# A change to a kernel

A Trainium2 kernel in raw Bass. Each change is traced through the code before it is run; then its result is given, and at the end why.

## The inputs

From the reference program:

~~~python
kernel_name = 'mk_hybrid_d2_jaxref_r8_ea5b22'
~~~

The reference program's inputs, by name, type and shape:

~~~text
L0_attn_a_hidden_states: float32 [2, 1024, 128]
L0_attn_a_attention_mask: float32 [4, 128]
L0_attn_a_rel_embeddings: float32 [64, 128]
L0_attn_a_Wq: float32 [128, 128]
L0_attn_a_bq: float32 [128]
L0_attn_a_Wk: float32 [128, 128]
L0_attn_a_bk: float32 [128]
L0_attn_a_Wv: float32 [128, 128]
L0_attn_a_bv: float32 [128]
L0_attn_a_Wo: float32 [128, 128]
L0_attn_a_bo: float32 [128]
L0_attn_a_ln_scale: float32 [128]
L0_attn_a_ln_bias: float32 [128]
L0_attn_b_Wz: float32 [128, 128]
L0_attn_b_bz: float32 [128]
L0_attn_b_Wx: float32 [128, 128]
L0_attn_b_bx: float32 [128]
L0_attn_b_WB: float32 [128, 16]
L0_attn_b_bB: float32 [16]
L0_attn_b_WC: float32 [128, 16]
L0_attn_b_bC: float32 [16]
L0_attn_b_Wdt: float32 [128, 128]
L0_attn_b_bdt: float32 [128]
L0_attn_b_A_log: float32 [128, 16]
L0_attn_b_Wout: float32 [128, 128]
L0_attn_b_bout: float32 [128]
L0_ffn_wqkv: float32 [2, 128, 1536]
L0_ffn_q_scale: float32 [2, 64]
L0_ffn_k_scale: float32 [2, 64]
L0_ffn_wo: float32 [2, 512, 128]
L0_ffn_ln_g: float32 [2, 128]
L0_ffn_ln_b: float32 [2, 128]
L0_ffn_w1: float32 [2, 128, 682]
L0_ffn_b1: float32 [2, 682]
L0_ffn_w2: float32 [2, 341, 128]
L0_ffn_b2: float32 [2, 128]
L1_attn_a_Wq: float32 [128, 256]
L1_attn_a_Wk: float32 [128, 256]
L1_attn_a_Wv: float32 [128, 256]
L1_attn_a_Wo: float32 [256, 128]
L1_attn_a_lambda_q1: float32 [16, 8]
L1_attn_a_lambda_k1: float32 [16, 8]
L1_attn_a_lambda_q2: float32 [16, 8]
L1_attn_a_lambda_k2: float32 [16, 8]
L1_attn_a_rms_scale: float32 [16]
L1_attn_b_w_qkv: float32 [6, 128, 384]
L1_attn_b_w_out: float32 [6, 128, 128]
L1_attn_b_b_out: float32 [6, 128]
L1_attn_b_gamma: float32 [6, 128]
L1_attn_b_beta: float32 [6, 128]
L1_ffn_w_gate: int32 [384, 128]
L1_ffn_w_up: int32 [384, 128]
L1_ffn_w_down: int32 [128, 384]
~~~

## The kernel

This version passes the check below. Parts that the changes do not touch are left out, as marked.

~~~python
import math
from contextlib import ExitStack, contextmanager
import numpy as np
import concourse.bass as bass
from concourse import mybir
F32 = mybir.dt.float32
BF16 = mybir.dt.bfloat16
I32 = mybir.dt.int32
ALU = mybir.AluOpType
ACT = mybir.ActivationFunctionType
AX = mybir.AxisListType
P = 128
D = 128
TOK = 2048
NT = TOK // P
NCH = TOK // 512
class Stage:
    def __init__(self, nc, tag):
        self.nc, self.tag, self.stack, self.sems = nc, tag, ExitStack(), []
    def sb(self, name, shape, dt=F32):
        return self.stack.enter_context(self.nc.sbuf_tensor(f"{self.tag}_{name}", shape, dt))
    def ps(self, name, shape, dt=F32):
        return self.stack.enter_context(self.nc.psum_tensor(f"{self.tag}_{name}", shape, dt))
    def sem(self, name):
        s = self.nc.alloc_semaphore(name=f"{self.tag}_{name}")
        self.sems.append(s)
        return s
# ... lines 28 to 31 left out
    st = Stage(nc, tag)
# ... lines 33 to 37 left out
class Norm:
    def __init__(self, st, x, out, eps, tag=""):
# ... lines 40 to 46 left out
    def apply(self, eng, t, normed):
        eng.tensor_scalar(self.out[:, t, :], self.x[:, t, :], self.mean[:, t:t + 1], self.rstd[:, t:t + 1],
                          ALU.subtract, ALU.mult).then_inc(normed, 1)
    def vector(self, dve):
# ... lines 51 to 58 left out
        dve.tensor_scalar(mean[:], mean[:], 0.5, None, ALU.mult).then_inc(moments, 1)
        dve.tensor_tensor(diff[:], diff[:], diff[:], ALU.mult).then_inc(moments, 1)
        dve.tensor_scalar(ssq[:], ssq[:], 1.0 / D, self.eps, ALU.mult, ALU.add).then_inc(moments, 1)
        dve.wait_ge(moments, 6)
        dve.scalar_tensor_tensor(ssq[:], diff[:], 0.25, ssq[:], ALU.mult, ALU.add).then_inc(moments, 1)
# ... lines 64 to 79 left out
def layer_norm(nc, st, x, out, eps, tag=""):
# ... lines 81 to 91 left out
def norm_and_turn(nc, st, x, xn, xT, eps, ident, pt, load, affine=None, affine_loaded=None):
    norm = Norm(st, x, xn, eps)
    turned, kept = st.sem("nt_turned"), st.sem("nt_kept")
    with nc.Block() as block:
# ... lines 96 to 114 left out
        def _(act):
# ... lines 116 to 118 left out
            for c in range(NCH):
                act.wait_ge(turned, c + 1)
                dst = xT[:, c * 512:(c + 1) * 512]
                if affine is None:
                    act.activation(dst, pt[:, c % 2, :], ACT.Copy).then_inc(kept, 1)
                else:
                    act.activation(dst, pt[:, c % 2, :], ACT.Identity, bias=affine[:, 1:2],
                                   scale=affine[:, 0:1]).then_inc(kept, 1)
HEADS = 16
HD = D // HEADS
SEQ = 1024
BATCH = TOK // SEQ
QT = SEQ // P
# ... lines 132 to 181 left out
def attn_a_prepare(nc, x, d, cst, xn, vh, qh, kh, kf, tab, win, inv_scale):
    ident = cst["ident"]
    with stage(nc, "ap") as st:
# ... lines 185 to 200 left out
        far = st.sb("far", [2 * HEADS, 2, TOK])
# ... lines 202 to 221 left out
        def load(sp):
# ... lines 223 to 226 left out
            sp.dma_start(bkrow[:], d["L0_attn_a_bk"].rearrange("(o n) -> o n", o=1).to_broadcast([P, D])).then_inc(loaded, 16)
            sp.dma_start(bvrow[:], d["L0_attn_a_bv"].rearrange("(o n) -> o n", o=1).to_broadcast([P, D])).then_inc(loaded, 16)
# ... lines 229 to 233 left out
        with nc.Block() as block:
            @block.sync
            def _(sp):
                n = 0
                sp.wait_ge(filled, 3)
                for slot in range(2):
                    for side in range(2):
                        flat = win[slot, side].rearrange("t (p c) -> p t c", p=P)
# ... lines 242 to 252 left out
                for side, order in ((0, K_PARTS), (1, Q_PARTS)):
                    for r, part in enumerate(order):
                        for b in range(BATCH):
                            dst = tab[b * HEADS:(b + 1) * HEADS, r * HD:(r + 1) * HD, side * (P + 1):(side + 1) * (P + 1)]
                            sp.dma_start(dst, tparts[:, side, part, :]).then_inc(stored, 16)
# ... lines 258 to 280 left out
            def _(pe):
# ... lines 282 to 284 left out
                for side in range(2):
                    mm = pe.matmul(banks[:, 1 + side, 0:P + 3], posk[:], sel[:, side, :], start=True, stop=True)
# ... lines 287 to 310 left out
            def _(dve):
# ... lines 312 to 315 left out
                dve.tensor_scalar(table[:, 1, :], banks[:, 2, 0:P + 3], inv_scale, None, ALU.mult).then_inc(table_ready, 1)
                dve.wait_ge(table_ready, 2)
                for i in range(4):
                    dve.tensor_scalar(far_w[:, i // 2, i % 2, :], head_of[:], table[:, i // 2, P + 1 + i % 2:P + 2 + i % 2], None,
                                      ALU.mult).then_inc(farw_ready, 1)
# ... lines 321 to 327 left out
                for c in range(NCH):
                    cs = slice(c * 512, (c + 1) * 512)
                    dve.wait_ge(copied, 2 * c + 1)
                    dve.tensor_scalar(val[:, 0, cs], banks[:, 3, :], bq[:, 0:1], inv_scale, ALU.add, ALU.mult).then_inc(evac, 1)
# ... lines 332 to 336 left out
                for c in range(NCH):
                    dve.wait_ge(v_mm, c + 1)
                    b, k0 = 4 * c // QT, 4 * c % QT
                    dst = vh[:, k0:k0 + 4, b * HEADS:(b + 1) * HEADS, :].rearrange("p t g e -> p t (g e)")
                    src = banks[:, 5, :].rearrange("p (t n) -> p t n", t=4)
                    bv = bvrow[:].rearrange("p (o n) -> p o n", o=1).to_broadcast([P, 4, D])
                    dve.tensor_tensor(dst, src, bv, ALU.add).then_inc(v_ready, 1)
# ... lines 344 to 346 left out
                for c in range(NCH):
                    for i in range(2):
                        dve.wait_ge(far_mm, 2 * c + i + 1)
                        dve.tensor_copy(far[:, i, c * 512:(c + 1) * 512], banks[0:2 * HEADS, 6 + i, :]).then_inc(far_ready, 1)
                dve.wait_ge(fhigh, 1)
                dve.tensor_tensor(far_rest[:], far[:], far_parts[:, :, 0, :], ALU.subtract).then_inc(step, 1)
# ... lines 353 to 355 left out
            def _(act):
                act.wait_ge(evac, 8)
                for i in range(2):
                    act.activation(parts[:, i, 0, :], val[:, i, :], ACT.Copy).then_inc(high_done, 1)
                for i in range(2):
                    act.wait_ge(step, i + 1)
                    act.activation(parts[:, i, 1, :], rest[:, i, :], ACT.Copy).then_inc(mid_done, 1)
                act.wait_ge(far_ready, 2 * NCH)
                act.activation(far_parts[:, :, 0, :], far[:], ACT.Copy).then_inc(fhigh, 1)
                act.wait_ge(step, 3)
                act.activation(far_parts[:, :, 1, :], far_rest[:], ACT.Copy).then_inc(fmid, 1)
# ... lines 367 to 374 left out
def since(eng, sem, value):
    if not isinstance(value, int) or value > 0:
        eng.wait_ge(sem, value)
def attn_a_heads(nc, cst, ctx, vh, qh, kh, kf, tab, win):
    ident = cst["ident"]
    G = BATCH * HEADS
    NSTEP = 2 * QT
    PAIRS = QT // 2
    with stage(nc, "ah") as st:
        q_s = st.sb("q", [KROWS, 2, SEQ], BF16)
        kp_s = st.sb("kp", [KROWS, 2, SEQ], BF16)
# ... lines 386 to 391 stand in the diff
        probT = st.sb("probT", [P, 2, QT, P])
        v_s = st.sb("v", [P, 2, QT, VCOLS])
        outT = st.sb("outT", [P, 2, P])
        gather = st.sb("gather", [P, HD])
        negmax = st.sb("negmax", [P, 2])
        rowsum = st.sb("rowsum", [P, 2, QT])
        rinv = st.sb("rinv", [P, 2, QT])
        masks = st.sb("masks", [P, 2, P])
        scores = st.ps("scores", [P, 2, 2, 512])
        turned = st.ps("turned", [P, QT, P])
        BW = 2 * (P + 1)
        shared = st.ps("shared", [P, 2, 512])
        outp = shared[:, 0, BW:BW + P]
        ctxp = shared[:, 1, BW:BW + QT * HD].rearrange("p (t e) -> p t e", t=QT)
        mask_loaded = st.sem("mask_loaded")
# ... lines 407 to 413 stand in the diff
        v_clear, v_placed = st.sem("v_clear"), st.sem("v_placed")
        pv_done, out_kept, gathered = st.sem("pv_done"), st.sem("out_kept"), st.sem("gathered")
        rinv_ready, ctx_kept = st.sem("rinv_ready"), st.sem("ctx_kept")
        def passes(eng, run):
            run(0, True, False)
            with eng.Fori(1, G // 2 - 1) as i:
                run(i, False, False)
            run(G // 2 - 1, False, True)
        with nc.Block() as block:
            @block.sync
            def _(sp):
                def load_head(g, par):
                    sp.dma_start(q_s[:, par, :], qh[g]).then_inc(ops_loaded[par], 16)
                    for side, k_s in enumerate((kp_s, km_s)):
                        sp.dma_start(k_s[0:STACK, par, :], kh[g]).then_inc(ops_loaded[par], 16)
                        sp.dma_start(k_s[STACK:KROWS, par, :], kf[side, g]).then_inc(ops_loaded[par], 16)
                    sp.dma_start(tb_s[:, par, :], tab[g]).then_inc(ops_loaded[par], 16)
# ... lines 431 to 437 stand in the diff
                        sp.wait_ge(win_stored, 64 * g + 32 * (half + 1))
                        for side, buf in ((1, pwin), (0, cwin)):
                            src = win[par, side][:, 0:2 * P * P].rearrange("t (p c) -> p t c", p=P)
                            sp.dma_start(buf[:, par, tiles, :], src[:, tiles, :]).then_inc(win_loaded[par][half], 16)
                def run(i, first, last):
                    for par in range(1 if last else 2):
                        g1 = 2 * i + par + 1
                        since(sp, window_added, QT * (g1 - 1))
                        load_head(g1, 1 - par)
                        window_trip(g1, 1 - par)
                sp.dma_start(masks[:, 0, :], cst["mask_c"]).then_inc(mask_loaded, 16)
                sp.dma_start(masks[:, 1, :], cst["mask_p"]).then_inc(mask_loaded, 16)
                sp.dma_start(gather[:], cst["gather8"]).then_inc(mask_loaded, 16)
# ... lines 451 to 454 left out
            def _(pe):
                def band_tiles(pair, par):
                    for k in range(2):
                        ts = slice((2 * pair + k) * P, (2 * pair + k + 1) * P)
                        pe.matmul(shared[:, k, 0:P + 1], q_s[0:STACK, par, ts], tb_s[:, par, 0:P + 1], start=True,
                                  stop=True)
                        mm = pe.matmul(shared[:, k, P + 1:BW], kp_s[0:STACK, par, ts], tb_s[:, par, P + 1:BW],
                                       start=True, stop=True)
                    mm.then_inc(band_mm, 1)
# ... lines 464 to 487 left out
                def turn(n, s):
                    pe.wait_ge(probs_ready, n + 1)
                    since(pe, kept_a, n)
                    since(pe, kept_v, n)
# ... lines 492 to 494 left out
                def times_v(n, s, g):
# ... lines 496 to 499 left out
                    since(pe, out_kept, n)
# ... lines 501 to 505 left out
                def add_parts(n, s, g):
                    pe.wait_ge(out_kept, n + 1)
                    if s % QT == 0:
                        since(pe, ctx_kept, g)
                    pe.matmul(ctxp[:, s % QT, :], outT[:, s % 2, :], gather[:], start=True,
                              stop=True).then_inc(gathered, 1)
                def run(i, first, last):
                    for s in range(NSTEP):
                        n, par, t = NSTEP * i + s, s // QT, s % QT
                        more = not (last and par == 1)
                        if t in (0, PAIRS - 1):
                            pe.wait_ge(win_loaded[par][t // (PAIRS - 1)], 32 * (i + 1))
                        if not (first and s < 2):
# ... lines 519 to 525 stand in the diff
                            add_parts(*back(i, s, 3, NSTEP))
                        if not (first and s < 1):
                            turn(n - 1, s - 1)
                        if more and t < PAIRS:
                            if t == 0:
                                pe.wait_ge(ops_loaded[1 - par], 96 * (i + 1 + par))
                            if not (first and s < 2):
                                pe.wait_ge(out_kept, n - 1)
                            if t == 2:
                                since(pe, ctx_kept, 2 * i + par)
                            band_tiles(t, 1 - par)
# ... lines 537 to 545 stand in the diff
                turn(QT * G - 1, NSTEP - 1)
                add_parts(*back(G // 2, 0, 2, NSTEP))
                times_v(*back(G // 2, 0, 1, NSTEP))
# ... lines 549 to 562 stand in the diff
                    dve.tensor_copy(outT[:, s % 2, :], outp).then_inc(out_kept, 1)
                def keep_ctx(g, par):
                    dve.wait_ge(probs_ready, QT * (g + 1))
                    dve.reciprocal(rinv[:, par, :], rowsum[:, par, :]).then_inc(rinv_ready, 1)
                    dve.wait_ge(rinv_ready, g + 1)
                    dve.wait_ge(gathered, QT * (g + 1))
                    over = rinv[:, par, :].rearrange("p (t e) -> p t e", e=1).to_broadcast([P, QT, HD])
                    dve.tensor_tensor(ctx[:, :, g, :], ctxp[:], over, ALU.mult).then_inc(ctx_kept, 1)
                def keep_turned(n, s):
                    dve.wait_ge(probs_turned, n + 1)
                    since(dve, pv_done, n - 1)
                    dve.tensor_copy(probT[:, s % 2, QT // 2:QT, :], turned[:, QT // 2:QT, :]).then_inc(kept_v, 1)
                def run(i, first, last):
                    for s in range(NSTEP):
                        n, par, t = NSTEP * i + s, s // QT, s % QT
                        if t % PAIRS == 0:
                            dve.wait_ge(win_loaded[par][t // PAIRS], 32 * (i + 1))
# ... lines 580 to 583 left out
                        dve.tensor_tensor(row[:, lo:hi], row[:, lo:hi], cwin[:, par, t, off:off + hi - lo],
                                          ALU.add).then_inc(window_added, 1)
                        dve.wait_ge(window_added, n + 1)
                        dve.tensor_reduce(negmax[:, s % 2:s % 2 + 1], row, AX.X, ALU.max, negate=True).then_inc(max_ready, 1)
                        if not (first and s < 2):
                            keep_out(n - 2, s)
                        if t == 2 and not (first and par == 0):
# ... lines 591 to 603 stand in the diff
                keep_turned(n - 1, NSTEP - 1)
                keep_out(n - 1, NSTEP - 1)
                keep_ctx(G - 1, 1)
            @block.scalar
            def _(act):
                def keep_turned(n, s):
# ... lines 610 to 620 stand in the diff
                        if s % QT == 0 and not first:
                            act.wait_ge(rinv_ready, 2 * i + s // QT - 1)
# ... lines 623 to 628 stand in the diff
            def _(pool):
# ... lines 630 to 637 stand in the diff
    with stage(nc, "af") as st:
        wo = st.sb("wo", [D, D])
        rows = st.sb("rows", [P, 3, D])
        ctxT = st.sb("ctxT", [D, 2, P])
        y = st.sb("y", [P, NT, D])
        z = st.sb("z", [P, NT, D])
        banks = st.ps("banks", [P, 4, 512])
# ... lines 645 to 648 left out
        with nc.Block() as block:
            @block.sync
            def _(sp):
                sp.dma_start(wo[:], d["L0_attn_a_Wo"]).then_inc(loaded, 16)
                for i, name in enumerate(("bo", "ln_scale", "ln_bias")):
                    src = d["L0_attn_a_" + name].rearrange("(o n) -> o n", o=1).to_broadcast([P, D])
# ... lines 655 to 670 left out
            def _(act):
                for t in range(NT):
# ... lines 673 to 675 left out
                    act.activation(ctxT[:, t % 2, :], banks[:, t % 2, 0:P], ACT.Copy).then_inc(kept, 1)
# ... lines 677 to 686 left out
        with nc.Block() as block:
            @block.vector
            def _(dve):
                for t in range(NT):
                    dve.tensor_tensor(z[:, t, :], z[:, t, :], rows[:, 1, :], ALU.mult).then_inc(scaled, 1)
# ... lines 692 to 699 left out
FF_HD = 64
# ... lines 701 to 705 left out
NEG = -1e30
def ffn_constants():
    f4 = np.float32
    half = np.arange(0, FF_HD, 2, dtype=f4)
    inv_freq = (f4(1.0) / np.power(f4(10000.0), half / f4(FF_HD))).astype(f4)
    t = np.arange(SEQ, dtype=f4)
    freqs = t[:, None] * inv_freq[None, :]
    base = ((half + f4(0.4 * FF_HD)) / f4(1.4 * FF_HD)).astype(f4)
# ... lines 714 to 723 left out
    mask = np.where(np.stack([allowed, first], axis=1), 0.0, NEG).astype(f4)
# ... lines 725 to 727 left out
    return {"rot": np.ascontiguousarray(rot), "local_mask": mask, "shift": shift}
# ... lines 729 to 740 left out
def row_of(ap, n):
    return ap.rearrange("(o n) -> o n", o=1).to_broadcast([n, ap.shape[0]])
# ... lines 743 to 752 left out
def ffn_qkv(nc, u, d, cst, layer, tag, qT, kT, v_own, v_prev):
    ident = cst["ident"]
    QK = (2, FF_HEADS, FF_HD)
    with stage(nc, tag) as st:
# ... lines 757 to 775 left out
        with nc.Block() as block:
            @block.sync
            def _(sp):
                sp.dma_start(w[:], d["L0_ffn_wqkv"][layer]).then_inc(loaded, 16)
                sp.dma_start(srow[:, 0, :], d["L0_ffn_q_scale"][bass.ts(layer, 1), :].to_broadcast([P, FF_HD])).then_inc(loaded, 16)
                sp.dma_start(srow[:, 1, :], d["L0_ffn_k_scale"][bass.ts(layer, 1), :].to_broadcast([P, FF_HD])).then_inc(loaded, 16)
# ... lines 782 to 791 left out
            def _(pe):
                def turn_h(c):
                    since(pe, h_kept, 2 * c)
# ... lines 795 to 797 left out
                def turn(t):
                    pe.wait_ge(k_scaled, t + 1)
                    pe.wait_ge(q_scaled, t + 1)
                    since(pe, kept, 2 * t)
# ... lines 802 to 809 left out
                for t in range(NT):
# ... lines 811 to 813 left out
                    since(pe, products, 3 * (t - 1))
                    since(pe, squared, t - 1)
# ... lines 816 to 818 left out
                    since(pe, v_kept, t)
# ... lines 820 to 827 left out
            def _(act):
                def keep(t):
                    act.wait_ge(turned, t + 1)
                    for i, (buf, pad) in enumerate(((qT, 0), (kT, FF_WIN))):
                        src = tp[:, i, :].rearrange("p (c n) -> p c n", c=FF_PAIRS)
                        act.activation(buf[:, :, pad + t * P:pad + (t + 1) * P], src, ACT.Copy).then_inc(kept, 1)
                def keep_h(c):
                    act.wait_ge(h_turned, c + 1)
                    act.activation(hT[0:64, c * 512:(c + 1) * 512], hp[0:64, :], ACT.Copy).then_inc(h_kept, 1)
                    n = 512 if (c + 1) * 512 % SEQ else 511
                    act.activation(hT[64:P, c * 512 + 1:c * 512 + 1 + n], hp[64:P, 0:n], ACT.Copy).then_inc(h_kept, 1)
                act.wait_ge(filled, 4)
                keep_h(0)
                for t in range(NT + 3):
                    if t < NT:
                        act.wait_ge(qk_done, t + 1)
                        since(act, summed, t - 1)
# ... lines 845 to 848 left out
                    if t < NT:
                        act.wait_ge(v_done, t + 1)
                        act.activation(v_own[:, t, :, 0:FF_HD], vp[:].rearrange("p (h e) -> p h e", h=FF_HEADS),
                                       ACT.Copy).then_inc(v_kept, 1)
# ... lines 853 to 857 left out
            def _(dve):
                dve.wait_ge(loaded, 64)
                half = FF_HD // 2
                for i in range(2):
                    cosrow = srow[:, i, :].rearrange("p (o e) -> p o e", o=1).to_broadcast([P, QT, FF_HD])
                    dve.tensor_tensor(rot[:, i, 0], rot[:, i, 0], cosrow, ALU.mult).then_inc(table_ready, 1)
                    for a, b in ((0, half), (half, 0)):
                        sinrow = srow[:, i, b:b + half].rearrange("p (o e) -> p o e", o=1).to_broadcast([P, QT, half])
                        dve.tensor_tensor(rot[:, i, 1, :, a:a + half], rot[:, i, 1, :, a:a + half], sinrow,
                                          ALU.mult).then_inc(table_ready, 1)
                dve.wait_ge(table_ready, 6)
                def times_cos(t):
                    dve.wait_ge(squared, t + 1)
                    since(dve, turned, t - 3)
                    src = qk[:, t % 2].rearrange("p i (h e) -> p i h e", e=FF_HD)
                    cosb = rot[:, :, 0, t % QT, :].rearrange("p i (o e) -> p i o e", o=1).to_broadcast([P, *QK])
                    dve.tensor_tensor(tc[:, t % 4], src, cosb, ALU.mult).then_inc(products, 1)
                def times_sin(t):
                    since(dve, rotated, 2 * (t - 1))
                    src = qk[:, t % 2].rearrange("p i (h e) -> p i h e", e=FF_HD)
                    for a, b in ((0, half), (half, 0)):
                        sinb = rot[:, :, 1, t % QT, a:a + half].rearrange("p i (o e) -> p i o e", o=1)
                        dve.tensor_tensor(ts_[:, t % 2, :, :, a:a + half], src[:, :, :, b:b + half],
                                          sinb.to_broadcast([P, 2, FF_HEADS, half]), ALU.mult).then_inc(products, 1)
                def clip(t):
                    dve.wait_ge(rooted, t + 1)
                    since(dve, q_scaled, t - 1)
                    since(dve, k_scaled, t - 1)
                    dve.tensor_scalar(rn[:, t % 2], norm[:, t % 2], 1e-12, None, ALU.max).then_inc(clipped, 1)
                for t in range(NT + 1):
# ... lines 888 to 896 left out
                    if t < NT:
                        since(dve, clipped, t - 1)
                        dve.tensor_reduce(norm[:, t % 2], sq[:, t % 2], AX.X, ALU.add).then_inc(summed, 1)
                    if t >= 1:
# ... lines 901 to 903 left out
                        rnb = rn[:, r % 2, 1, :].rearrange("p (h o) -> p h o", o=1).to_broadcast([P, FF_HEADS, FF_HD])
                        dve.tensor_tensor(tc[:, r % 4, 1], tc[:, r % 4, 1], rnb, ALU.mult).then_inc(k_scaled, 1)
            @block.gpsimd
            def _(pool):
# ... lines 908 to 913 left out
                for t in range(NT + 1):
# ... lines 915 to 918 left out
                    if t >= 1:
# ... lines 920 to 922 left out
                        rnb = rn[:, r % 2, 0, :].rearrange("p (h o) -> p h o", o=1).to_broadcast([P, FF_HEADS, FF_HD])
                        pool.tensor_tensor(tc[:, r % 4, 0], tc[:, r % 4, 0], rnb, ALU.mult).then_inc(q_scaled, 1)
def ffn_windows(nc, u, d, cst, layer, tag, qT, kT, v_own, v_prev):
    ident = cst["ident"]
    HB = FF_HEADS // 2
    with stage(nc, tag) as st:
        wo = st.sb("wo", [P, FF_PAIRS, D])
        mask = st.sb("mask", [P, 2, P])
# ... lines 931 to 948 left out
        with nc.Block() as block:
            @block.sync
            def _(sp):
                sp.dma_start(wo[:], d["L0_ffn_wo"][layer].rearrange("(c p) n -> p c n", p=P)).then_inc(loaded, 16)
                sp.dma_start(mask[:], d["local_mask"]).then_inc(loaded, 16)
            @block.tensor
            def _(pe):
                def score(t):
# ... lines 957 to 959 left out
                    for b in range(2):
                        pe.matmul(scores[:, b, :], identb[:], maskb[:, which].rearrange("p h n -> p (h n)"),
                                  start=True, stop=False, skip_group_check=True)
                        for h4 in range(HB):
                            rows, pair = slice(b * 64, b * 64 + 64), h4
                            for w in range(2):
                                k0 = t * P + w * FF_WIN
                                mm = pe.matmul(scores[w * 64:w * 64 + 64, b, h4 * P:(h4 + 1) * P],
                                               qT[rows, pair, t * P + w * 64:t * P + w * 64 + 64],
                                               kT[rows, pair, k0:k0 + P], start=False,
# ... lines 970 to 978 left out
                def times_v(t):
                    pe.wait_ge(t_kept, t + 1)
                    since(pe, o_ready, 2 * t)
# ... lines 982 to 987 left out
                def turn_o(t):
                    pe.wait_ge(o_ready, 2 * t + 2)
                    since(pe, oT_kept, t)
# ... lines 991 to 994 left out
                def project(t):
                    pe.wait_ge(oT_kept, t + 1)
                    since(pe, added, t)
# ... lines 998 to 1014 left out
            def _(act):
                def keep(t):
                    act.wait_ge(probs_turned, t + 1)
                    since(act, pv_done, t - 1)
                    act.activation(probT[:, t % 2], turned[:].rearrange("p b (h n) -> p (b h) n", h=HB), ACT.Copy).then_inc(t_kept, 1)
                def keep_o(t):
                    act.wait_ge(o_turned, t + 1)
                    since(act, projected, t - 1)
                    act.activation(oT[:, t % 2].rearrange("p c n -> p (c n)"), oTp[:], ACT.Copy).then_inc(oT_kept, 1)
# ... lines 1024 to 1034 left out
            def _(dve):
                dve.wait_ge(loaded, 32)
                dve.tensor_copy(maskb[:], mask[:].rearrange("p k (o n) -> p k o n", o=1).to_broadcast([P, 2, HB, P])).then_inc(cast, 1)
                dve.tensor_copy(identb[:], ident[:]).then_inc(cast, 1)
                def normalise(t):
                    dve.wait_ge(pv_done, t + 1)
                    sums = outp[:, :, 0:HB * 65].rearrange("p b (h e) -> p b h e", e=65)
                    since(dve, o_ready, 2 * (t - 1))
                    since(dve, o_turned, t - 1)
                    dve.reciprocal(rinv[:, t % 2].rearrange("p (b h o) -> p b h o", b=2, o=1), sums[:, :, :, 64:65]).then_inc(inverted, 1)
                    dve.wait_ge(inverted, t + 1)
                    for b in range(2):
                        rb = rinv[:, t % 2, b * HB:(b + 1) * HB].rearrange("p (h o) -> p h o", o=1).to_broadcast([P, HB, FF_HD])
                        dve.tensor_tensor(o[:, t % 2, b * HB:(b + 1) * HB, :], sums[:, b, :, 0:FF_HD], rb, ALU.mult).then_inc(o_ready, 1)
# ... lines 1049 to 1051 left out
                for t in range(NT + 4):
                    if t < NT:
# ... lines 1054 to 1060 left out
                        for b in range(2):
                            mb = mx[:, t % 2, b * HB:(b + 1) * HB].rearrange("p (h o) -> p h o", o=1).to_broadcast([P, HB, P])
# ... lines 1063 to 1067 left out
def ffn_glu(nc, u, d, cst, layer, tag):
    ident, shift = cst["ident"], cst["shift"]
    with stage(nc, tag) as st:
# ... lines 1071 to 1084 left out
        with nc.Block() as block:
            @block.sync
            def _(sp):
# ... lines 1088 to 1095 left out
                sp.dma_start(b2[:], d["L0_ffn_b2"][bass.ts(layer, 1), :].to_broadcast([P, D])).then_inc(loaded, 16)
# ... lines 1097 to 1108 left out
            def _(act):
                act.activation(h[:, :, 0:64], u[:, :, 0:64], ACT.Copy)
# ... lines 1111 to 1116 left out
        with nc.Block() as block:
# ... lines 1118 to 1143 left out
            def _(pool):
                b2v = b2[:].rearrange("p (o n) -> p o n", o=1).to_broadcast([P, NT, D])
# ... lines 1146 to 1156 left out
            def _(dve):
# ... lines 1158 to 1162 left out
                for c in range(NCH):
                    for j, (a, b) in enumerate(HID_CUT):
# ... lines 1165 to 1168 left out
                        dve.scalar_tensor_tensor(hid[0:b - a, c % 2, j, :], banks[0:b - a, j, :], b1[0:b - a, j:j + 1],
                                                 act_g[0:b - a, c % 2, j, :], ALU.add, ALU.mult).then_inc(hid_done, 1)
# ... lines 1171 to 1187 left out
def attn_b_prepare(nc, x, d, cst, xn, xT, banks, z, dt, dtx):
    with stage(nc, "bp") as st:
# ... lines 1190 to 1201 left out
        with nc.Block() as block:
# ... lines 1203 to 1223 left out
            def _(dve):
# ... lines 1225 to 1238 left out
                dve.tensor_tensor(dtx[:], dtx[:], dt[:], ALU.mult).then_inc(dtx_ready, 1)
def attn_b_scan(nc, d, xT, banks, dt, dtx, y):
    with stage(nc, "bs") as st:
# ... lines 1242 to 1253 left out
        with nc.Block() as block:
# ... lines 1255 to 1288 left out
            def _(dve):
                dve.wait_ge(loaded, 80)
                for i in range(2):
                    src = wrow[:, i, :].rearrange("p (n o) -> p n o", o=1).to_broadcast([D, NSTATE, D])
                    dve.tensor_copy(wrep[:, i, :, :], src).then_inc(repeated, 1)
                dve.wait_ge(a_exp, 1)
                dve.tensor_scalar(a[:], a[:], -1.0, None, ALU.mult).then_inc(a_ready, 1)
                def feed(k):
# ... lines 1297 to 1301 left out
                    dve.scalar_tensor_tensor(inp[:, k % 2, :], banks[:, bank:bank + 2, :].rearrange("p b c -> p (b c)"),
                                             brow[:, 0, n:n + 1], dtx[:, tok:tok + SEQ], ALU.add, ALU.mult).then_inc(inp_ready, 1)
                def scan(k):
# ... lines 1305 to 1308 left out
                    dve.tensor_tensor_scan(h[:, k % 2, :], decay[:, k % 2, :], inp[:, k % 2, :], 0.0, ALU.mult,
                                           ALU.add).then_inc(scanned, 1)
                def weigh(k):
# ... lines 1312 to 1317 left out
                    dve.scalar_tensor_tensor(hc[:, k % 2, :], banks[:, bank:bank + 2, :].rearrange("p b c -> p (b c)"),
                                             brow[:, 1, n:n + 1], h[:, k % 2, :], ALU.add, ALU.mult).then_inc(hc_ready, 1)
# ... lines 1320 to 1335 left out
def attn_b_finish(nc, x, d, banks, z, y):
    with stage(nc, "bf") as st:
# ... lines 1338 to 1340 left out
        with nc.Block() as block:
# ... lines 1342 to 1355 left out
            def _(dve):
                for c in range(NCH):
                    cs = slice(c * 512, (c + 1) * 512)
                    dve.tensor_tensor(y[:, cs], y[:, cs], z[:, cs], ALU.mult).then_inc(gated, 1)
                dve.wait_ge(loaded, 32)
                bv = b[:].rearrange("p (o n) -> p o n", o=1).to_broadcast([P, NT, D])
# ... lines 1362 to 1367 left out
DF_HD = 8
# ... lines 1369 to 1382 left out
def diff_prepare(nc, x, d, cst, qh, kh, vh, neglam):
    ident = cst["ident"]
    WD = HEADS * DF_V
    with stage(nc, "dp") as st:
# ... lines 1387 to 1401 left out
        def load(sp):
            for i, name in enumerate("qkv"):
                sp.dma_start(w[:, i, :], d["L1_attn_a_W" + name]).then_inc(loaded, 16)
            for i, name in enumerate(("q1", "k1", "q2", "k2")):
                src = d["L1_attn_a_lambda_" + name].rearrange("(o h) e -> o (h e)", o=1).to_broadcast([P, HEADS * DF_HD])
                sp.dma_start(lamrow[:, i, :], src).then_inc(loaded, 16)
        norm_and_turn(nc, st, x, xn, xT, 1e-5, ident, banks[:, 0:2, :], load)
        with nc.Block() as block:
            @block.sync
            def _(sp):
                for r in range(UNITS):
                    sp.wait_ge(split, r + 1)
                    dst_all, order = ((qh, Q_PARTS), (kh, K_PARTS))[r // 2]
                    for b in range(BATCH):
                        g0 = b * HEADS + r % 2 * 8
                        for j, part in enumerate(order):
                            dst = dst_all[2 * g0:2 * g0 + 16, j * DF_HD:(j + 1) * DF_HD, :]
                            sp.dma_start(dst, parts[:, r % 2, part, b * SEQ:(b + 1) * SEQ]).then_inc(stored[r % 2], 16)
# ... lines 1420 to 1439 left out
            def _(act):
                act.wait_ge(lam_step, 3)
                act.activation(lam[:], lam[:], ACT.Exp).then_inc(lam_exp, 1)
                for r in range(UNITS):
# ... lines 1444 to 1446 left out
                    act.activation(parts[:, r % 2, 0, :], val[:, r % 2, :], ACT.Copy).then_inc(high, 1)
                    act.wait_ge(less, r + 1)
                    act.activation(parts[:, r % 2, 1, :], rest[:, r % 2, :], ACT.Copy).then_inc(mid, 1)
            @block.vector
            def _(dve):
                dve.wait_ge(loaded, 7 * 16)
                for i in range(2):
                    dve.tensor_tensor(lamprod[:, i, :], lamrow[:, 2 * i, :], lamrow[:, 2 * i + 1, :], ALU.mult).then_inc(lam_step, 1)
                dve.wait_ge(lam_step, 2)
                dve.tensor_reduce(lam[:], lamprod[:].rearrange("p i (h e) -> p i h e", e=DF_HD), AX.X, ALU.add).then_inc(lam_step, 1)
                for r in range(UNITS):
                    for c in range(NCH):
# ... lines 1459 to 1462 left out
                        dve.tensor_scalar(val[:, r % 2, c * 512:(c + 1) * 512], banks[:, c % 2, :], factor, None,
                                          ALU.mult).then_inc(evac, 1)
# ... lines 1465 to 1468 left out
                for t in range(NT // 2):
                    dve.wait_ge(v_mm, t + 1)
                    b, k0 = 2 * t // QT, 2 * t % QT
                    dst = vh[:, k0:k0 + 2, b * HEADS:(b + 1) * HEADS, :].rearrange("p t g e -> p t (g e)")
                    dve.tensor_copy(dst, banks[:, 2 + t % 2, :].rearrange("p (t n) -> p t n", t=2)).then_inc(v_ready, 1)
# ... lines 1474 to 1478 left out
def diff_heads(nc, cst, d, ctx, vh, qh, kh, neglam):
    ident = cst["ident"]
    G = BATCH * HEADS
    NSTEP = 2 * QT
    M2 = 64
    with stage(nc, "dh") as st:
        q_s = st.sb("q", [P, 2, SEQ], BF16)
        k_s = st.sb("k", [P, 2, SEQ], BF16)
        mask = st.sb("mask", [P, P])
# ... lines 1488 to 1503 left out
        mask_loaded, cast = st.sem("mask_loaded"), st.sem("cast")
# ... lines 1505 to 1517 left out
        with nc.Block() as block:
            @block.sync
            def _(sp):
# ... lines 1521 to 1525 left out
                def run(i, first, last):
                    for par in range(1 if last else 2):
                        g1 = 2 * i + par + 1
                        since(sp, scored[1], QT * (g1 - 1))
                        load_head(g1, 1 - par)
                sp.dma_start(mask[:], d["causal"]).then_inc(mask_loaded, 16)
                sp.dma_start(gather[:], cst["gather16"]).then_inc(mask_loaded, 16)
# ... lines 1533 to 1535 left out
            def _(pe):
# ... lines 1537 to 1552 left out
                def turn(n, s, g):
                    t = s % QT
                    pe.wait_ge(combined, n + 1)
                    since(pe, turned_kept, n)
# ... lines 1557 to 1599 left out
            def _(dve):
                dve.wait_ge(mask_loaded, 32)
                dve.tensor_copy(maskb[:], mask[:]).then_inc(cast, 1)
# ... lines 1603 to 1608 left out
                def take_coef(n, s, g):
                    dve.wait_ge(inverted, n + 1)
                    since(dve, combined, n - 1)
                    dve.scalar_tensor_tensor(coef[:, s % 2:s % 2 + 1], rinv[:, s // QT, s % QT, 1:2],
                                             rowsum[:, s // QT, s % QT, 0:1], neglam[:, bass.ts(g, 1)],
                                             ALU.mult, ALU.mult).then_inc(coef_ready, 1)
                def combine(n, s, g):
# ... lines 1616 to 1618 left out
                    dve.scalar_tensor_tensor(both[:, s % 2, 0:width], prob[:, s % 2, 1, 0:width], coef[:, s % 2:s % 2 + 1],
                                             prob[:, s % 2, 0, 0:width], ALU.mult, ALU.add).then_inc(combined, 1)
# ... lines 1621 to 1625 left out
                def keep_ctx(g, par):
                    dve.wait_ge(gathered, QT * (g + 1))
                    over = rinv[:, par, :, 0:1].to_broadcast([P, QT, DF_V])
                    dve.tensor_tensor(ctx[:, :, g, :], ctxp[:], over, ALU.mult).then_inc(ctx_kept, 1)
# ... lines 1630 to 1656 left out
            def _(act):
                def keep_turned(n, s, g):
# ... lines 1659 to 1661 left out
                    act.activation(probT[:, s % 2, 0:t + 1, :], turned[:, 0:t + 1, :], ACT.Copy).then_inc(turned_kept, 1)
# ... lines 1663 to 1687 left out
def diff_finish(nc, x, d, cst, ctx):
    ident = cst["ident"]
    G = BATCH * HEADS
    with stage(nc, "dz") as st:
# ... lines 1692 to 1700 left out
        with nc.Block() as block:
# ... lines 1702 to 1706 left out
            def _(act):
# ... lines 1708 to 1710 left out
                for t in range(NT):
# ... lines 1712 to 1714 left out
                    act.activation(oT[:, t % 2, :, :], banks[:, t % 2, 0:2 * P].rearrange("p (c n) -> p c n", c=2),
                                   ACT.Copy).then_inc(kept, 1)
            @block.vector
            def _(dve):
                dve.wait_ge(loaded, 32)
                dve.tensor_scalar(srow[:], srow[:], 1.0 - LAMBDA_INIT, None, ALU.mult).then_inc(s_ready, 1)
# ... lines 1721 to 1723 left out
                dve.tensor_scalar(ms[:], ms[:], 1.0 / DF_V, 1e-5, ALU.mult, ALU.add).then_inc(meaned, 1)
# ... lines 1725 to 1728 left out
                for qt in range(QT):
                    rb = ms[:, qt, :].rearrange("p (g o) -> p g o", o=1).to_broadcast([P, G, DF_V])
                    dve.tensor_tensor(ctx[:, qt], ctx[:, qt], rb, ALU.mult).then_inc(scaled, 1)
                for qt in range(QT):
                    sb_ = srow[:].rearrange("p (o e) -> p o e", o=1).to_broadcast([P, G, DF_V])
                    dve.wait_ge(scaled, qt + 1)
                    dve.tensor_tensor(ctx[:, qt], ctx[:, qt], sb_, ALU.mult).then_inc(weighted, 1)
# ... lines 1736 to 1759 left out
def swiglu(nc, x, d, cst, tag):
    ident = cst["ident"]
    with stage(nc, tag) as st:
# ... lines 1763 to 1778 left out
        with nc.Block() as block:
# ... lines 1780 to 1813 left out
            def _(dve):
                dve.wait_ge(loaded, 48)
                dve.tensor_scalar(w[:], wi[:], DEQUANT, None, ALU.mult).then_inc(w_ready, 1)
# ... lines 1817 to 1820 left out
                for k in range(NCH * SW_CUT):
# ... lines 1822 to 1826 left out
                    dve.tensor_tensor(hid[:, c % 2, j, :], banks[:, 3 + j, :], act_g[:, c % 2, j, :], ALU.mult).then_inc(hid_done, 1)
# ... lines 1828 to 1842 left out
def linear_layer(nc, y, d, cst, layer):
    ident = cst["ident"]
    with stage(nc, "ll") as st:
# ... lines 1846 to 1866 left out
        def load(sp):
# ... lines 1868 to 1871 left out
            sp.dma_start(bo[:], d["L1_attn_b_b_out"][bass.ts(layer, 1), :].to_broadcast([P, D])).then_inc(loaded, 16)
        norm_and_turn(nc, st, y, h, hT, 1e-5, ident, banks[:, 6:8, :], load, affine, (loaded, 80))
        with nc.Block() as block:
# ... lines 1875 to 1927 left out
            def _(act):
                for b in range(BATCH):
# ... lines 1930 to 1938 left out
                    act.activation(vT[:, b, :], two(banks[:, 4:6, :]), ACT.Copy).then_inc(v_kept, 1)
                    act.wait_ge(q_turned, b + 1)
                    act.activation(q[:, b].rearrange("p t n -> p (t n)"), two(banks[:, 6:8, :]), ACT.Copy).then_inc(q_kept, 1)
                for b in range(BATCH):
                    act.wait_ge(mw_done, b + 1)
                    act.activation(mw[:, b, :], banks[:, 5, 0:D], ACT.Copy).then_inc(mw_kept, 1)
            @block.vector
            def _(dve):
# ... lines 1947 to 1954 left out
                for b in range(BATCH):
# ... lines 1956 to 1959 left out
                    dve.tensor_tensor(k[:, b], k[:, b], kb, ALU.mult).then_inc(k_ready, 1)
                for b in range(BATCH):
                    dve.wait_ge(m_done, b + 1)
                    dve.wait_ge(q_inv, b + 1)
                    dve.tensor_scalar(mT[:, b, :], banks[:, 4, 0:D], qinv[:, b:b + 1], None, ALU.mult).then_inc(m_kept, 1)
# ... lines 1965 to 2031 left out
~~~

## The check

Each version is built for the chip and then run in the instruction-level simulator with its race detector on. The run must end, and the outputs must be finite and agree with the reference within bounds. A version can fail by a data race, a semaphore race, a deadlock, NaN or inf, wrong values, a read of memory that it has not written, or a refusal by the build. The simulator fills memory that was never written with NaN and refuses most reads of bytes that still belong to an earlier tile.

## Change 1, to the kernel above

~~~diff
--- before.py
+++ after.py
@@ -386,6 +386,8 @@
         km_s = st.sb("km", [KROWS, 2, SEQ], BF16)
         tb_s = st.sb("tb", [STACK, 2, 2 * (P + 1)], BF16)
         band = st.sb("band", [P, 2, QT, P])
+        raw = st.sb("raw", [P, 2, 2, 2, P + 1])
+        far = st.sb("far", [P, 2, 2, P])
         cwin = st.sb("cwin", [P, 2, QT, 2 * P])
         pwin = st.sb("pwin", [P, 2, QT, 2 * P])
         prob = st.sb("prob", [P, 2, SEQ])
@@ -407,7 +409,7 @@
         ops_loaded = [st.sem(f"ops_loaded{i}") for i in range(2)]
         win_stored = st.sem("win_stored")
         win_loaded = [[st.sem(f"win_loaded{i}_{half}") for half in range(2)] for i in range(2)]
-        band_mm, band_kept = st.sem("band_mm"), st.sem("band_kept")
+        band_mm, band_raw, far_masked, band_kept = (st.sem(n) for n in ("band_mm", "band_raw", "far_masked", "band_kept"))
         base_done, window_added = st.sem("base_done"), st.sem("window_added")
         max_ready, probs_ready = st.sem("max_ready"), st.sem("probs_ready")
         probs_turned, kept_a, kept_v = st.sem("probs_turned"), st.sem("kept_a"), st.sem("kept_v")
@@ -431,7 +433,7 @@
                 def window_trip(g, par):
                     for half in range(2):
                         tiles = slice(half * PAIRS, (half + 1) * PAIRS)
-                        sp.wait_ge(band_kept, 2 * QT * g + QT * (half + 1))
+                        sp.wait_ge(band_kept, PAIRS * g + PAIRS // 2 * (half + 1))
                         for side in range(2):
                             dst = win[par, side].rearrange("t (p c) -> p t c", p=P)[:, tiles, 0:P]
                             sp.dma_start(dst, band[:, side, tiles, :]).then_inc(win_stored, 16)
@@ -519,7 +521,7 @@
                             pe.wait_ge(probs_ready, n - 1)
                         base(s)
                         if more and 1 <= t <= PAIRS:
-                            pe.wait_ge(band_kept, 4 * (PAIRS * (2 * i + par + 1) + t))
+                            pe.wait_ge(band_raw, PAIRS * (2 * i + par + 1) + t)
                         if not (first and s < 2):
                             times_v(*back(i, s, 2, NSTEP))
                         if not (first and s < 3):
@@ -537,9 +539,9 @@
                 pe.wait_ge(mask_loaded, 48)
                 pe.wait_ge(ops_loaded[0], 96)
                 for pair in range(PAIRS):
-                    since(pe, band_kept, 4 * pair)
+                    since(pe, band_raw, pair)
                     band_tiles(pair, 0)
-                pe.wait_ge(band_kept, 4 * PAIRS)
+                pe.wait_ge(band_raw, PAIRS)
                 passes(pe, run)
                 times_v(*back(G // 2, 0, 2, NSTEP))
                 add_parts(*back(G // 2, 0, 3, NSTEP))
@@ -549,14 +551,6 @@
                 add_parts(*back(G // 2, 0, 1, NSTEP))
             @block.vector
             def _(dve):
-                def keep_band(pair, pairs):
-                    dve.wait_ge(band_mm, pairs)
-                    for k in range(2):
-                        for side in range(2):
-                            o = side * (P + 1)
-                            dve.scalar_tensor_tensor(band[:, side, 2 * pair + k, :], masks[:, side, :],
-                                                     shared[:, k, o + P:o + P + 1], shared[:, k, o:o + P],
-                                                     ALU.mult, ALU.add).then_inc(band_kept, 1)
                 def keep_out(n, s):
                     dve.wait_ge(pv_done, n + 1)
                     since(dve, gathered, n - 1)
@@ -591,13 +585,6 @@
                             keep_ctx(2 * i + par - 1, 1 - par)
                         if not (first and s < 1):
                             keep_turned(n - 1, s - 1)
-                        if t < PAIRS and not (last and par == 1):
-                            if t == 0:
-                                dve.wait_ge(win_stored, 64 * (2 * i + par + 1))
-                            keep_band(t, PAIRS * (2 * i + par + 1) + t + 1)
-                dve.wait_ge(mask_loaded, 48)
-                for pair in range(PAIRS):
-                    keep_band(pair, pair + 1)
                 passes(dve, run)
                 n = QT * G
                 keep_out(n - 2, NSTEP - 2)
@@ -610,11 +597,18 @@
                     act.wait_ge(probs_turned, n + 1)
                     since(act, pv_done, n - 1)
                     act.activation(probT[:, s % 2, 0:QT // 2, :], turned[:, 0:QT // 2, :], ACT.Copy).then_inc(kept_a, 1)
+                def keep_band(pair, pairs):
+                    act.wait_ge(band_mm, pairs)
+                    since(act, band_kept, pairs - 2)
+                    act.activation(raw[:, pair % 2].rearrange("p k s c -> p k (s c)"), shared[:, :, 0:BW],
+                                   ACT.Copy).then_inc(band_raw, 1)
                 def run(i, first, last):
                     for s in range(NSTEP):
-                        n = NSTEP * i + s
+                        n, par, t = NSTEP * i + s, s // QT, s % QT
                         if not (first and s < 1):
                             keep_turned(n - 1, s - 1)
+                        if t < PAIRS and not (last and par == 1):
+                            keep_band(t, PAIRS * (2 * i + par + 1) + t + 1)
                         act.wait_ge(max_ready, n + 1)
                         if not (first and s < 2):
                             act.wait_ge(probs_turned, n - 1)
@@ -623,6 +617,8 @@
                         act.activation(prob[:, s % 2, :], scores[:, s % 2, :, :].rearrange("p b c -> p (b c)"), ACT.Exp,
                                        bias=negmax[:, s % 2:s % 2 + 1],
                                        accum_out=rowsum[:, s // QT, s % QT:s % QT + 1]).then_inc(probs_ready, 1)
+                for pair in range(PAIRS):
+                    keep_band(pair, pair + 1)
                 passes(act, run)
                 keep_turned(QT * G - 1, NSTEP - 1)
             @block.gpsimd
@@ -630,8 +626,25 @@
                 def run(i, first, last):
                     for par in range(2):
                         place_v(pool, v_s, vh, HD, v_placed, pv_done, 2 * i + par, par, first)
+                        if not (last and par == 1):
+                            pool.wait_ge(win_stored, 64 * (2 * i + par + 1))
+                            for pair in range(PAIRS):
+                                finish_band(pair, PAIRS * (2 * i + par + 1) + pair + 1)
+                def finish_band(pair, pairs):
+                    pool.wait_ge(band_raw, pairs)
+                    since(pool, band_kept, pairs - 1)
+                    pair_of = raw[:, pair % 2]
+                    mask = masks[:].rearrange("p (k s) c -> p k s c", k=1).to_broadcast([P, 2, 2, P])
+                    pool.tensor_tensor(far[:], mask, pair_of[:, :, :, P:P + 1].to_broadcast([P, 2, 2, P]),
+                                       ALU.mult).then_inc(far_masked, 1)
+                    pool.wait_ge(far_masked, pairs)
+                    dst = band[:, :, 2 * pair:2 * pair + 2, :].rearrange("p s k c -> p k s c")
+                    pool.tensor_tensor(dst, pair_of[:, :, :, 0:P], far[:], ALU.add).then_inc(band_kept, 1)
                 pool.memset(v_s[:], 0.0).then_inc(v_clear, 1)
                 pool.wait_ge(v_clear, 1)
+                pool.wait_ge(mask_loaded, 48)
+                for pair in range(PAIRS):
+                    finish_band(pair, pair + 1)
                 passes(pool, run)
 def attn_a_finish(nc, x, d, cst, xn, ctx):
     ident = cst["ident"]
~~~

### Trace

1. The diff, hunk by hunk.
 - Buffers: `raw` [P,2,2,2,129] and `far` [P,2,2,128] are added in SBUF, fp32.
 - Semaphores: `band_raw` and `far_masked` are added; `band_mm` and `band_kept` stay.
 - SP: the `window_trip` threshold goes from 8 per head to `PAIRS * g + PAIRS // 2 * (half + 1)`.
 - PE: the wait inside `run` becomes `band_raw, PAIRS * (2 * i + par + 1) + t`; the prologue waits move to `band_raw` too.
 - DVE: `keep_band`, its `win_stored` wait and its `mask_loaded` wait go.
 - ACT: `keep_band` copies `shared[:, :, 0:BW]` (two PSUM banks) into `raw[:, pair % 2]`, in the prologue and for t < 4.
 - Pool: `finish_band` multiplies mask by far column, adds, and writes `band`; it waits on `win_stored` and `mask_loaded`.

2. Shapes and legality. QT = 8, PAIRS = 4, BW = 258. `raw[:, pair % 2]` is [P,2,2,129]; folding (s c) gives [P,2,258], equal to `shared[:, :, 0:258]`. The matmuls write columns 0:129 and 129:258 for both k, so every copied byte is written. Column 128 of each side is the far value, as in the removed `o + P`. The Pool operands are `masks` as [P,1,2,128] broadcast over k, the far column broadcast over c, and `band` permuted to p k s c. Each has three free dimensions, and the partition stays dim 0. Does Pool touch PSUM? No: `raw`, `far`, `masks` and `band` are SBUF, and ACT does the PSUM read, which respects the Trainium skill's PSUM page. The arithmetic is still mask × far + base in fp32. `ah_far` does not clash with `ap_far`, because the tag differs.

3. Space. `raw` is 8 × 129 × 4 = 4128 bytes and `far` is 2048 bytes per partition. The printed stage buffers are dominated by two windows of 16384 and several of 8192 or fewer, far from 208 KiB; the full total cannot be formed.

4. `raw` slots. ACT waits `since(act, band_kept, pairs - 2)`. Prologue pairs = 1 and 2 do not wait. Pairs = 3 reuses slot 0 after `band_kept` ≥ 1, which Pool posts on the add that reads slot 0; the multiply completed before that through `far_masked`. In the loop, i = 1, par = 0, t = 0 has pairs = 13 and waits for 11, the last user of the same slot (pair index 10). The parity agrees because 4 pairs per head is even.

5. `far` and `band`. `far` is rewritten after `since(pool, band_kept, pairs - 1)`, so the previous add has completed; its read follows `far_masked` ≥ pairs. Same-queue order alone would not be enough on Pool, but these are semaphore waits. For `band`, the first head has no earlier reader. For head g1 = 2i+par+1, Pool waits `win_stored` ≥ 64·g1; each head posts 2 halves × 2 sides × 16 = 64, so all earlier stores have landed. SP's half 0 of head g waits 4g+2 and half 1 waits 4g+4, exactly the pairs covering tiles 0–3 and 4–7.

6. Removed DVE waits. `mask_loaded` protected `masks`, now read only by Pool, which has `pool.wait_ge(mask_loaded, 48)`. `win_stored` protected `band`, and that wait moved to Pool. PE keeps its own wait on `mask_loaded` for `gather`. `tb_s` reload: SP loads head g1 over head g1−2 after its own earlier wait for `band_kept` of g1−2, which follows `band_raw`, `band_mm` and the matmuls. That ordering survives.

7. Banks 0 and 1 of `shared` hold the band columns, `outp` (bank 0) and `ctxp` (bank 1). DVE used to read everything there; now ACT reads the band while DVE reads the others. Can they overlap? The skill's PSUM page counts even two reads by different engines on one bank and quadrant as a collision, so order is needed.
 - Step n, t < 4: PE issues `times_v` for n−2 and `add_parts` for n−3, then waits `out_kept` ≥ n−1, so DVE has finished `outp` of n−2 before `band_tiles`. ACT reads after `band_mm`.
 - Step n+1: PE waits `band_raw` for that pair before `times_v(n-1)`, so `pv_done` and DVE's next `outp` read follow ACT's read. `base` goes to `scores`.
 - For t = 3, the closing wait is the one at t = 4, inside `1 <= t <= PAIRS`.
 - The first two steps skip the `out_kept` wait, when no `outp` read has yet been enabled.

8. `ctxp` against ACT. The last `add_parts` of head 2i+par−1 has tile index n−3 at t = 2. It comes after the `band_raw` wait for pair 1, so `keep_ctx` follows ACT's pair-1 read. PE then waits `ctx_kept` ≥ 2i+par before `band_tiles` at t = 2, so ACT's pair-2 read follows `keep_ctx`. At i = 0, par = 0 both sides skip. In the last head, `more` is false and no band is read. Both directions are ordered.

9. Is there a cycle through ACT? At step n ACT runs `keep_turned(n-1)`, then `keep_band`, then Exp n. `keep_band` needs PE's `band_tiles`, which needs `turn(n-1)` (Exp n−1, done) and `out_kept` n−1. DVE reaches `keep_out(n-2)` after its reduce for n, which needs `base(n)`, already issued by PE. No link needs Exp n. `keep_ctx` at t = 2 needs `probs_ready` up to n−2, also done. DVE lines 580–583 are left out.

10. Is there a cycle through Pool? At t = 2, ACT needs `band_kept` ≥ 4·g1+1, so Pool must be past `place_v` of head 2i+par and `win_stored` ≥ 64·g1. The body of `place_v` is left out; by its arguments it reuses the slot of head 2i+par−2, whose last `times_v` runs at t = 1 of the preceding head. `win_stored` 64·g1 needs stores of head g1−1, whose bands finished in the preceding head's steps; SP's gate there, `window_added` ≥ 8(g1−2), concerns still older heads. `times_v` of head 2i+par at t = 2 needs v placed, and Pool does that before the bands of g1. For head 0, Pool finishes the four prologue pairs first, then `place_v(0)`; the prologue needs only PE, ACT, masks and SP's loads of head 0. In the final run, `not (last and par == 1)` drops the same four pairs on PE, ACT and Pool. Trips therefore match: 4 × 32 = 128 pairs everywhere.

11. Semaphores. `band_raw` has only ACT as incrementer; `band_kept` and `far_masked` only Pool. They rise by one in a serial order, so no wait can be met by different increments.

12. Weighing. No fault was found. The riskiest new access is ACT's read of both `shared` banks beside DVE's `outp` and `ctxp` reads. It is closed by `pe.wait_ge(band_raw, PAIRS * (2 * i + par + 1) + t)` on one side and the `out_kept` and `ctx_kept` waits before `band_tiles` on the other. The remaining risk lies in unprinted lines. The forecast is that the version should pass.

Verdict before the run: it passes the check (chance of passing: 88 in 100).

### Result

The version passed the check.

## Why change 1 passed

A near version deadlocked:

~~~text
DeadlockException: Deadlock detected!
simulate(): machine quiescent with 14 timeline(s) still parked — deadlock:
  Core 0: ACT waits for PE, PE waits for ACT.
  The program has branches, so an instruction said to be still to come may never run.
  Core 0: ACT is stuck at I-3057 (Activation, kernel.py:599): ah_probs_turned (Sem118) is 0 and must be >= 1. PE I-696 (Matmult, kernel.py:495) would add 1, but comes 8 instructions after I-688, where PE is stuck; 47 more instructions would add to it.
  Core 0: PE is stuck at I-688 (EventSemaphore, just before 
~~~

From that version to this one:

~~~diff
--- before.py
+++ after.py
@@ -608,6 +608,6 @@
                         if not (first and s < 1):
                             keep_turned(n - 1, s - 1)
-                        if 1 <= t <= PAIRS and not (last and par == 1):
-                            keep_band(t - 1, PAIRS * (2 * i + par + 1) + t)
+                        if t < PAIRS and not (last and par == 1):
+                            keep_band(t, PAIRS * (2 * i + par + 1) + t + 1)
                         act.wait_ge(max_ready, n + 1)
                         if not (first and s < 2):
~~~

The easiest place to break was the order of ACT's band copy against `keep_turned`. PE, at a step with `1 <= t <= PAIRS`, runs `pe.wait_ge(band_raw, PAIRS * (2 * i + par + 1) + t)` before `turn(n - 1, s - 1)`. ACT needs that turn in `keep_turned(n - 1, s - 1)`, so the copy of pair t−1 must already stand ahead of it on ACT's queue.

The passing version calls `keep_band(t, ...)` one step earlier, before that step's Exp. Its input is ready: `band_tiles(t, 1 - par)` at that PE step needs no result of that Exp.

The near version delayed the copy to `keep_band(t - 1, ...)`, after `keep_turned`. At n = 1, PE needs `band_raw` ≥ 5, while the prologue gave 4. The fifth increment is ACT's `keep_band(0, 5)`, queued behind `keep_turned(0, 0)`, which needs `probs_turned` ≥ 1. The message shows ACT stuck with `ah_probs_turned` 0, and the PE matmul that would add 1 eight instructions after I-688. The message is cut before naming PE's semaphore; likely `band_raw`. The rule shows in the message, where the matmul stands behind the instruction at which PE is stuck: each queue waits in order.

On a chip. No chip run of this version is shown, and a pass in the simulator leaves that open.

The trace in hindsight. The forecast was right. Step 9 decided it, but only in part: it traced what `keep_band` needs and did not name PE's `band_raw` wait standing ahead of `turn(n-1)`, the link that closed the near version's cycle. Step 7 names that wait, for bank order only.

Step 1 is false: "goes from 8 per head". The old wait was `2 * QT * g + QT * (half + 1)`, so 16 per head and 8 per half; the new one is 4 per head.

Step 3's "far from 208 KiB" rests on unprinted buffers, step 7's "`base` goes to `scores`" on an unprinted body, and step 10 on the unprinted `place_v`. The pass settles the space doubt and, for the simulated run, the doubt about cycles.

To carry over. When PSUM evacuation moves to another engine, place each copy on that engine's queue before any wait that depends on the producer getting past its own wait for that copy, and count the first trip after the prologue.
